# A change to a kernel

A Trainium2 kernel in Tile. Each change is traced through the code before it is run; then its result is given, and at the end why.

## The inputs

From the reference program:

~~~python
kernel_name = 'mk_xattn_seq_d2_seqx_r4_93c8c7'
~~~

The reference program's inputs, by name, type and shape:

~~~text
x: float32 [4, 512, 320]
ctx_768: float32 [4, 1601, 192]
L0_xattn_n1_g: float32 [320]
L0_xattn_n1_b: float32 [320]
L0_xattn_q1: float32 [320, 320]
L0_xattn_k1: float32 [320, 320]
L0_xattn_v1: float32 [320, 320]
L0_xattn_o1_w: float32 [320, 320]
L0_xattn_o1_b: float32 [320]
L0_xattn_n2_g: float32 [320]
L0_xattn_n2_b: float32 [320]
L0_xattn_q2: float32 [320, 320]
L0_xattn_k2: float32 [192, 320]
L0_xattn_v2: float32 [192, 320]
L0_xattn_o2_w: float32 [320, 320]
L0_xattn_o2_b: float32 [320]
L0_xattn_n3_g: float32 [320]
L0_xattn_n3_b: float32 [320]
L0_xattn_ff_w1: float32 [320, 2560]
L0_xattn_ff_b1: float32 [2560]
L0_xattn_ff_w2: float32 [1280, 320]
L0_xattn_ff_b2: float32 [320]
L1_xattn_n1_g: float32 [320]
L1_xattn_n1_b: float32 [320]
L1_xattn_q1: float32 [320, 320]
L1_xattn_k1: float32 [320, 320]
L1_xattn_v1: float32 [320, 320]
L1_xattn_o1_w: float32 [320, 320]
L1_xattn_o1_b: float32 [320]
L1_xattn_n2_g: float32 [320]
L1_xattn_n2_b: float32 [320]
L1_xattn_q2: float32 [320, 320]
L1_xattn_k2: float32 [192, 320]
L1_xattn_v2: float32 [192, 320]
L1_xattn_o2_w: float32 [320, 320]
L1_xattn_o2_b: float32 [320]
L1_xattn_n3_g: float32 [320]
L1_xattn_n3_b: float32 [320]
L1_xattn_ff_w1: float32 [320, 2560]
L1_xattn_ff_b1: float32 [2560]
L1_xattn_ff_w2: float32 [1280, 320]
L1_xattn_ff_b2: float32 [320]
~~~

## The kernel

This version passes the check below. Parts that the changes do not touch are left out, as marked.

~~~python
from collections import deque
from contextlib import ExitStack
import concourse.bass as bass
import concourse.tile as tile
from concourse import mybir
from concourse.masks import make_identity
from concourse._compat import with_exitstack
F32 = mybir.dt.float32
F32R = mybir.dt.float32r
I32 = mybir.dt.int32
AF = mybir.ActivationFunctionType
ALU = mybir.AluOpType
AX = mybir.AxisListType
PSUM = bass.MemoryType.PSUM
B, N, D = 4, 512, 320
S2, CTX = 1601, 192
H, DH = 20, 16
FF = 4 * D
L = 2
EPS = 1e-5
P = 128
NQ = N // P
W = N // 2
G, HG = 5, 4
GD = HG * DH
SLOT = 32
GT = GD // SLOT
VW = DH + 1
NC2 = (S2 + P - 1) // P
DK = [(0, 0, 112), (1, 112, 112), (2, 224, 96)]
CK = [(0, 0, 96), (1, 96, 96)]
KB = CTX // 32
QT = (NC2 - 1) * 32
TAIL = S2 - 4 * QT
PIECE = 140
HALF = (QT + 32) // 2
NHC = FF // P
AHEAD = 8
PARTS = [(0, 2 * HG), (2 * HG, H)]
FK = [(0, 0, P), (1, P, P)]
REST = D - 2 * P
NAMES = (
    "n1_g n1_b q1 k1 v1 o1_w o1_b n2_g n2_b q2 k2 v2 o2_w o2_b n3_g n3_b ff_w1 ff_b1 ff_w2 ff_b2"
).split()
class Pace:
    def __init__(self):
        self.at = {"PE": 0.0, "ACT": 0.0, "DVE": 0.0}
        self.free = [i * 1e-6 for i in range(8)]
        self.ready = [0.0] * 8
        self.bank_of = {}
        self.tiles = {}
        self.mode = None
        self.opens = {}
    def first(self):
        i = min(range(8), key=lambda i: self.free[i])
        assert self.free[i] < 1e8, self.bank_of
        return i
    def give(self, i, t):
        self.bank_of = {n: k for n, k in self.bank_of.items() if k != i}
        self.bank_of[t.tensor.name] = i
        self.opens[i] = self.free[i]
        self.free[i] = 1e9
    def unread(self, t):
        b = self.bank_of[t.tensor.name]
        self.free[b] = self.ready[b]
    def see(self, r):
        i = r.ins
        kind = type(i).__name__
        banks = {self.bank_of.get(x.bass_ap.tensor.name) for x in list(i.ins) + list(i.outs) if hasattr(x, "bass_ap")}
        banks.discard(None)
        sizes = []
        for x in list(i.outs) + list(i.ins):
            if hasattr(x, "bass_ap"):
                n = 1
                for _, k in list(x.ap)[1:]:
                    n *= k
                sizes.append(n)
        if kind == "InstMatmult":
            (b,) = banks
            mode = tuple(i.tile_size or (P, P))
            if mode != self.mode:
                self.at["PE"] = max([self.at["PE"], *self.tiles.values()]) + 0.25
                self.tiles, self.mode = {}, mode
            pos = tuple(i.tile_position or (0, 0))
            self.at["PE"] = max(self.at["PE"], self.opens.get(b, 0.0) + 0.1)
            one = i.ins[0].dtype == F32R
            cost = max(sizes[0] * (1 if one else 4) / 2280, 0.06)
            self.tiles[pos] = max(self.tiles.get(pos, 0.0), self.at["PE"]) + cost
            self.ready[b] = self.tiles[pos]
            return r
        eng = "ACT" if "Activat" in str(i.engine) else "DVE"
        n = max(sizes)
        cost, more, late = (0.112 + n / 1400, 0.16, 0.1) if eng == "ACT" else (0.065 + n / 960, 0.16, 0.17)
        if eng == "DVE" and not banks:
            cost = 0.13 + n / 5900 if "Transpose" in kind else 0.18 + n / 960
        start = max([self.at[eng]] + [self.ready[b] + late for b in banks])
        self.at[eng] = start + cost
        for b in banks:
            self.free[b] = start + cost + more
        return r
def slices(n, k):
    out, at = [], 0
    for i in range(k):
        w = n // k + (i < n % k)
        out.append((at, w))
        at += w
    return out
@with_exitstack
def kernel_body(ctx: ExitStack, tc: tile.TileContext, x, context, ws, out):
    nc = tc.nc
    dma = nc.sync.dma_start
    const = ctx.enter_context(tc.tile_pool(name="const", bufs=1))
    wpool = ctx.enter_context(tc.tile_pool(name="weights", bufs=1))
    one = ctx.enter_context(tc.tile_pool(name="one", bufs=1))
    two = ctx.enter_context(tc.tile_pool(name="two", bufs=2))
    three = ctx.enter_context(tc.tile_pool(name="three", bufs=3))
    dram = ctx.enter_context(tc.tile_pool(name="dram", bufs=1, space=bass.MemoryType.DRAM))
    ps = ctx.enter_context(tc.tile_pool(name="ps", bufs=1, space=PSUM))
    pace_of = Pace()
    see = pace_of.see
    def bank(name, shape=(P, 512)):
        i = pace_of.first()
        t = ps.tile(list(shape), F32, tag=f"bank{i}", name=name)
        pace_of.give(i, t)
        return t
    ctx.enter_context(tc.manual_schedule())
    ident = const.tile([P, P], F32, name="ident")
    make_identity(nc, ident)
    mvs = [const.tile([P, 6, 2], F32, name=f"mv{i}") for i in range(2)]
    for mv in mvs:
        nc.gpsimd.memset(mv[:, NQ:], 1.0)
    columns_of = const.tile([P, NC2 * H * VW + SLOT - VW], F32, name="vals")
    nc.gpsimd.memset(columns_of, 1.0)
    vals = columns_of[:, : NC2 * H * VW].rearrange("p (c h w) -> p c h w", h=H, w=VW)
    nmax = [const.tile([P, (HG + 1) * NQ], F32, name=f"nmax{i}") for i in range(2)]
    for nm in nmax:
        nc.gpsimd.memset(nm[:, HG * NQ :], 0.0)
    kbuf = [const.tile([P, 4 * QT + P], F32, name=f"kT{i}") for i in range(4)]
    qbuf = [const.tile([P, 2, 2, N // 2], F32, name=f"q{i}") for i in range(5)]
    mrows = [const.tile([P, N], F32, name=f"m{i}") for i in range(2)]
    for m in mrows:
        nc.gpsimd.memset(m, 0.0)
    units_of = const.tile([P, P], F32, name="units")
# ... lines 144 to 147 left out
    xrows = [const.tile([P, NQ * D + W3 - D], F32, name=f"x{b}") for b in range(B)]
# ... lines 149 to 152 left out
    def load_x(b):
        src = x[b].rearrange("(c p) d -> p c d", p=P)
        def part(t):
            dma(out=xs[b][:, t], in_=src[:, t])
            loaded[b] = clock["round"] if t == NQ - 1 else 1 << 30
        return [lambda t=t: part(t) for t in range(NQ)]
    wself = wpool.tile([P, 9 * D], F32, name="wself")
    wq1, wk1, wv1 = (wself[:, i * 3 * D : (i + 1) * 3 * D].rearrange("p (k d) -> p k d", d=D) for i in range(3))
    wo = wpool.tile([P, 3, D], F32, name="wo")
    w1 = wpool.tile([P, 2, 2 * FF], F32, name="w1")
# ... lines 163 to 167 left out
    w1r = wpool.tile([P, FF], F32, name="w1r")
    w2 = wpool.tile([P, NHC, D], F32, name="w2")
# ... lines 170 to 177 left out
    own = const.tile([P, 7, N], F32, name="pr")
# ... lines 179 to 185 left out
    def half_place():
        these = outs[at_place["kind"]]
        these.rotate(1)
        return these[0]
    def place():
        these = places[at_place["kind"]]
        at_place["i"] = (at_place["i"] + 1) % len(these)
        return these[at_place["i"]]
    b1 = wpool.tile([P, 2 * NHC], F32, name="b1")
    brow = [wpool.tile([P, D], F32, name=f"brow{i}") for i in range(2)]
    lng = [wpool.tile([P, 3], F32, name=f"lng{i}") for i in range(3)]
    lnb = [wpool.tile([P, 3], F32, name=f"lnb{i}") for i in range(3)]
    loads = deque()
    def now(fs):
        for f in fs:
            f()
    def load_rows(t, w, chunks):
        return [lambda k=k, at=at, n=n: dma(out=t[:n, k, :], in_=w[at : at + n, :]) for k, at, n in chunks]
    def load_columns(t, v, chunks):
        with nc.allow_non_contiguous_dma(reason="a vector's elements go to partitions"):
            for k, at, n in chunks:
                dma(out=t[:n, k : k + 1], in_=v[at : at + n].rearrange("(p o) -> p o", o=1))
    def load_row(t, v):
        dma(out=t, in_=v.rearrange("(o d) -> o d", o=1).to_broadcast([P, D]))
    def load_bias(l, i):
        if i > 2:
            l, i = l + 1, i - 3
        if l < L:
            load_row(brow[(3 * l + i) % 2], ws[l][("o1_b", "o2_b", "ff_b2")[i]])
    def load_norm(l, i):
        for t, v in ((lng[i], ws[l][f"n{i + 1}_g"]), (lnb[i], ws[l][f"n{i + 1}_b"])):
            load_columns(t, v, FK if i == 2 else DK)
            if i == 2:
                for half in range(2):
                    load_columns(t[half * REST :], v, [(2, 2 * P, REST)])
    def load_self(l):
        return [lambda: load_norm(l, 0)] + [
            f for t, n in ((wq1, "q1"), (wk1, "k1"), (wv1, "v1")) for f in load_rows(t, ws[l][n], DK)
        ]
    def load_out(l, name):
        return load_rows(wo, ws[l][name], DK)
    def load_cross(l):
        def quarter(t, n, i):
            dma(out=t[i * 32 : (i + 1) * 32], in_=ws[l][n].rearrange("(k p) d -> p k d", p=32))
        return (
            [lambda: load_norm(l, 1)]
            + load_rows(wq2, ws[l]["q2"], DK)
            + load_rows(wv2, ws[l]["v2"], CK)
            + [lambda t=t, n=n, i=i: quarter(t, n, i) for t, n in ((wk_q, "k2"), (wv_q, "v2")) for i in range(4)]
        )
    def load_ff(l):
        def small():
            load_norm(l, 2)
            with nc.allow_non_contiguous_dma(reason="a vector's elements go to partitions"):
                dma(out=b1, in_=ws[l]["ff_b1"].rearrange("(c p) -> p c", p=P))
        return [small]
    def load_first(l):
        def last_rows(half):
            dma(
                out=w1r[half * REST : (half + 1) * REST, :],
                in_=ws[l]["ff_w1"][2 * P :, half * FF : (half + 1) * FF],
            )
# ... lines 248 to 283 left out
        for kind in ("self", "cross"):
# ... lines 285 to 289 left out
    at = 0
# ... lines 291 to 297 left out
        u.before = attn[i - 1] if i else None
        u.m = (i % (2 * B * G)) % (B * G)
        u.early = u.cross and u.m == 0
# ... lines 301 to 310 left out
    clock = {"round": 0, "credit": 0.0, "lights": 0, "slots": 0, "tiles": None, "beside": True}
    ALIKE = ("project", "early", "proj", "values")
    LIGHT = 0.01
    stage = [0] * B
    start = {"on": True}
    def step_bank(shape, name):
        return bank(name, shape)
    def warm(n):
        ps = step_bank([P, 512], "wps")
        for _ in range(n):
            see(nc.tensor.matmul(ps[:, : 4 * P], lhsT=ident, rhs=fill, start=True, stop=True))
        pace_of.unread(ps)
    def yes():
        return True
    def add(chain, cost, f, due, ready=yes, soon=yes):
        chains[chain].append((cost if isinstance(cost, tuple) else (cost,), due, ready, soon, f))
    def late_by(n):
        if clock["tiles"] is None or sum(chains[n][0][0]) < 0.1:
            return 0
        return 0 if (n in ALIKE) == clock["tiles"] else 3
    def pick(heavy=True):
        heads = [
            (q[0][1] + late_by(n), n)
            for n, q in chains.items()
            if q and (heavy or sum(q[0][0]) < 0.1) and q[0][2]() and q[0][3]() and (q[0][0][0] != LIGHT or clock["lights"] > 0 and (clock["beside"] or q[0][1] <= clock["round"] + 0))
        ]
        return min(heads)[1] if heads else None
    def run(chain):
        costs, _, ready, _, f = chains[chain].popleft()
        assert ready(), chain
        f()
        clock["credit"] -= sum(costs)
    def pace():
        todo = []
        for q in chains.values():
            due = 1 << 30
            for costs, d, *_ in reversed(q):
                due = min(due, d)
                todo.append((due, sum(costs)))
        most = total = 0.0
        for due, cost in sorted(todo):
            total += cost
            most = max(most, total / max(1, due - clock["round"]))
        return most
    def next_cost():
        name = pick()
        return None if name is None else sum(chains[name][0][0])
    def tick():
        clock["round"] += 1
        clock["credit"] = max(-2.0, min(4.0, clock["credit"] + pace()))
    def steps(beside, lights=1):
        tick()
        clock["lights"], clock["slots"] = lights, 4
        clock["tiles"] = True if beside is None else None
        done = 0
        clock["beside"] = beside is not None
        heavy = True
        while True:
            name = pick(heavy)
            if name is None:
                break
            cost = sum(chains[name][0][0])
            if cost >= 0.1:
                share = (2.2, 1.1) if beside else (9.0, 9.0) if beside is False else (0.5, 0.75, 1.5)
                least = cost * share[done] if done < len(share) else 3.0
                if clock["credit"] < (3.0 if beside is False else least):
                    if beside is not None:
                        break
                    heavy = False
                    continue
                done += 1
                clock["beside"] = True
                if clock["tiles"] is not None:
# ... lines 384 to 390 left out
    def until(test, name):
        while not test():
            assert chains[name], name
            run(name)
    def guess_root(var, a=None):
        a, h, y = (
            a if i == 0 and a is not None else two.tile([P, 3, 3], F32, tag=f"root{i}", name=f"root{i}")[:, :, :2]
            for i in range(3)
        )
        z = two.tile([P, 6], F32, tag="root3", name="root3").rearrange("p (a b) -> p a b", b=2)
# ... lines 401 to 404 left out
        ))
        see(nc.vector.tensor_scalar(y.bitcast(I32), z.bitcast(I32), -1, 0x5F3759DF, ALU.mult, ALU.add))
        eng = nc.vector if start["on"] else nc.gpsimd
        eng.tensor_scalar(h, a, -0.5, None, ALU.mult)
        return h, y, z
    def better_root(h, y, z):
        eng = nc.vector if start["on"] else nc.gpsimd
        eng.tensor_tensor(z, y, y, ALU.mult)
        eng.tensor_tensor(z, z, h, ALU.mult)
        if start["on"]:
            eng.scalar_tensor_tensor(y, z, 1.5, y, ALU.add, ALU.mult)
            return
        eng.tensor_scalar(z, z, 1.5, None, ALU.add)
        eng.tensor_tensor(y, y, z, ALU.mult)
    hn_used = []
    readers = []
    def may_overwrite():
        return len(readers) < 2 or readers[-2]()
    def add_norm(l, b, i, put, done, due):
        xb = xs[b]
        s = {}
        def stats(t):
            if t == 0:
                hn_used.append(b)
                mvs.reverse()
                s["mv"] = mvs[0]
            if t == 0:
                s["plain"] = start["on"]
            if s["plain"]:
                st = three.tile([P, 6], F32, tag="st6", name="st6")
                see(nc.vector.bn_stats(st, xb[:, t, :]))
                see(nc.vector.bn_aggr(s["mv"][:, t, :], st))
                return
            if t == 0:
                s["st"] = two.tile([P, NQ, 6], F32, tag="st24", name="st24")
            see(nc.vector.bn_stats(s["st"][:, t, :], xb[:, t, :]))
        def join():
            s["round"] = -1
            if s["plain"]:
                return
            st, mv = s["st"], s["mv"]
            apart = two.tile([P, NQ], F32, tag="apart", name="apart")
            mean, var = mv[:, :NQ, 0], mv[:, :NQ, 1]
            nc.gpsimd.tensor_tensor(apart, st[:, :, 1], st[:, :, 4], ALU.subtract)
            nc.gpsimd.tensor_tensor(mean, st[:, :, 1], st[:, :, 4], ALU.add)
            nc.gpsimd.tensor_tensor(var, st[:, :, 2], st[:, :, 5], ALU.add)
            nc.gpsimd.tensor_tensor(apart, apart, apart, ALU.mult)
            nc.gpsimd.tensor_scalar(mean, mean, 0.5, None, ALU.mult)
            nc.gpsimd.tensor_scalar(apart, apart, 0.25, None, ALU.mult)
            nc.gpsimd.tensor_scalar(var, var, 1.0 / D, None, ALU.mult)
            nc.gpsimd.tensor_tensor(var, var, apart, ALU.add)
            s["a"] = two.tile([P, 3, 3], F32, tag="root0", name="root0")[:, :, :2]
            nc.gpsimd.tensor_scalar(s["a"], mv[:, :, 1], EPS, None, ALU.add)
            s["round"] = clock["round"]
        def root(step):
            if step == 0:
                s["root"] = guess_root(s["mv"][:, :, 1]) if s["plain"] else guess_root(None, s["a"])
                s["rstd"] = [s["root"][1][:, t // 2, t % 2 : t % 2 + 1] for t in range(NQ)]
            for _ in range(step + 1):
                better_root(*s["root"])
            s["round"] = clock["round"]
        first = i < 2 and b == 0 or i == 0 and (b == 1 or l == 0)
        groups_of = DK if i < 2 else FK + [(2, 2 * P, REST)]
        def normalise(t):
            if t == 0:
                s["turned"] = one.tile([P, 11 * NQ * SLOT], F32, tag="hn", name="hn")
            if first:
                to = s["turned"][:, t * D : (t + 1) * D]
            else:
                s["row"] = one.tile([P, D], F32, tag="row", name="row")
                to = s["row"]
            see(nc.vector.tensor_scalar(
                to, xb[:, t, :], s["mv"][:, t, 0:1], s["rstd"][t], ALU.subtract, ALU.mult,
            ))
            if first and not start["on"]:
                nc.gpsimd.tensor_tensor(xb[:, t, :], xb[:, t, :], brow[(3 * l + i) % 2], ALU.add)
            s["round"] = clock["round"]
        def turn_squares(t):
            blocks = s["turned"].rearrange("p (b t r) -> p b t r", t=NQ, r=SLOT)
            for k, at, n in groups_of:
                nb = (n + SLOT - 1) // SLOT
                see(nc.vector.transpose(
                    blocks[:, 4 * k : 4 * k + nb, t, :],
                    s["row"][:, at : at + nb * SLOT].rearrange("p (b r) -> p b r", r=SLOT),
                ))
            nc.gpsimd.tensor_tensor(xb[:, t, :], xb[:, t, :], brow[(3 * l + i) % 2], ALU.add)
            s["round"] = clock["round"]
        def send(j):
            if j == 0:
                s["hT"] = two.tile([P, 3, N], F32, tag="hT", name="hT")
                readers.append(done)
            nk = sum(n > j * SLOT for _, _, n in groups_of)
            for a in range(P // SLOT):
                rows = slice(a * SLOT, (a + 1) * SLOT)
                to = slice(j * SLOT, (j + 1) * SLOT)
                blocks = s["turned"].rearrange("p (b w) -> p b w", w=P)
                dma(out=s["hT"][to, :nk, a * P : (a + 1) * P], in_=blocks[rows, j : j + 4 * nk - 3 : 4, :])
                if i == 2 and j < 2:
                    to = slice(REST + j * SLOT, REST + (j + 1) * SLOT)
                    dma(out=s["hT"][to, 2, a * P : (a + 1) * P], in_=blocks[rows, 8 + j, :])
            if j == 3:
                hn_used.pop()
            s["round"] = clock["round"]
        def scale(k, n):
            n += REST if n == REST else 0
            hT = s["hT"][:n, k, :]
            see(nc.scalar.activation(hT, hT, AF.Identity, bias=lnb[i][:n, k : k + 1], scale=lng[i][:n, k : k + 1]))
            if k == 2:
                put(s["hT"])
        def turn(k, at, n):
            if k == 0:
                s["hT"] = two.tile([P, 3, N], F32, tag="hT", name="hT")
                readers.append(done)
            ps = step_bank([P, N], "hps")
            tokens = ps.rearrange("p (a t r) -> p t a r", t=NQ, r=SLOT)
            for t in range(NQ):
                see(nc.tensor.transpose(tokens[:n, t], s["turned"][:, t * D + at : t * D + at + n], ident))
            if k == 1 and start["on"]:
                see(nc.vector.tensor_scalar(
                    s["hT"][:n, k, :], ps[:n, :],
                    lng[i][:n, k : k + 1], lnb[i][:n, k : k + 1], ALU.mult, ALU.add,
                ))
            else:
                see(nc.scalar.activation(
                    s["hT"][:n, k, :], ps[:n, :], AF.Identity,
                    bias=lnb[i][:n, k : k + 1], scale=lng[i][:n, k : k + 1],
                ))
            if k == 2:
                hn_used.pop()
                put(s["hT"])
        for t in range(NQ):
            add(
                "norm", LIGHT, lambda t=t: stats(t), due - 28 + t,
                (lambda: stage[b] == 3 * l + i and not hn_used and b in loaded) if t == 0 else yes,
                (lambda: b == 0 or clock["round"] >= loaded[b] + 5) if t == 0 else yes,
            )
        add("norm", 0.0, join, due - 24)
        for step in range(2):
            add(
                "norm", 0.0 if step else LIGHT, lambda step=step: root(step), due - 24 + step, yes,
                lambda: clock["round"] > s["round"],
            )
        for t in range(NQ):
            add(
                "norm", LIGHT, lambda t=t: normalise(t), due - 20 + t, yes,
                (lambda: clock["round"] >= s["round"] + 1) if t == 0 else yes,
            )
            if not first:
                add("norm", LIGHT, lambda t=t: turn_squares(t), due - 20 + t)
        if first:
            for k, at, n in groups_of:
                add(
                    "norm", 0.58, lambda k=k, at=at, n=n: turn(k, at, n), due - 6 + 2 * k,
                    may_overwrite if k == 0 else yes, lambda: clock["round"] >= s["round"] + 1,
                )
            return
        for j in range(0, 4, 2):
            add(
                "norm", 0.0, lambda j=j: (send(j), send(j + 1)), due - 15 + j,
                may_overwrite if j == 0 else yes,
                lambda j=j: clock["round"] >= s["round"] + (1 if j == 0 else 0),
            )
        rest = 6 if i < 2 else 20 if b == 0 else 4
        for order, (k, _, n) in enumerate(groups_of):
            add(
                "norm", LIGHT, lambda k=k, n=n: scale(k, n), due - 6 + 2 * order, yes,
                lambda: clock["round"] >= s["round"] + rest,
            )
    CGRP = [(c0, min(2, NC2 - c0)) for c0 in range(0, NC2, 2)]
    ctx_in = {}
    def load_context(b, i):
        c0, n = CGRP[i]
        t = ctx_room[i % 2]
        rows = min(S2, (c0 + n) * P) - c0 * P
        full = rows // P
        if full:
            dma(
                out=t[:, :full, :],
                in_=context[b, c0 * P : (c0 + full) * P, :].rearrange("(c p) d -> p c d", p=P),
            )
        if rows % P:
            see(nc.vector.memset(t[rows % P // SLOT * SLOT :, full, :], 0.0))
            dma(out=t[: rows % P, full, :], in_=context[b, (c0 + full) * P : S2, :])
        ctx_in[b, i] = t, clock["round"]
    saved = [dram.tile([P, KB, QT + 32], F32, name=f"ctxT{b}") for b in range(B)]
    saved_tail = [dram.tile([CK[0][2], 2, TAIL], F32, name=f"tail{b}") for b in range(B)]
    outs_of = [dram.tile([G, P, N], F32, name=f"outs{b}") for b in range(B)]
    one_over = [dram.tile([H, N], F32, name=f"over{b}") for b in range(B)]
    def add_context(l, b, put, due, free):
        s = {}
        def tiles():
            s["cT"] = one.tile([P, KB, QT + 32], F32, tag="ctxT", name="ctxT")
            s["tail"] = one.tile([CK[0][2], 2, TAIL], F32, tag="tail", name="tail")
        def later(n):
            return lambda: clock["round"] >= s["round"] + n
        def load(k):
            if k == 0:
                tiles()
                dma(out=s["tail"], in_=saved_tail[b])
            dma(out=s["cT"][:, k : k + 2, :], in_=saved[b][:, k : k + 2, :])
            s["round"] = clock["round"]
        def save(k):
            dma(out=saved[b][:, k, :], in_=s["cT"][:, k, :])
            s["round"] = clock["round"]
        if l:
            for k in range(0, KB, 2):
                add("context", 0.0, lambda k=k: load(k), due - 14 + k, free if k == 0 else yes, later(2) if k else yes)
            add("context", 0.0, lambda: put(s), due - 2, yes, later(4))
            return
        def turn(i):
            if i == 0:
                tiles()
            c0, n = CGRP[i]
            t, _ = ctx_in.pop((b, i))
            for c in range(n):
                at = (c0 + c) * 32
                see(nc.vector.transpose(s["cT"][:, :, at : at + 32], t[:, c, :]))
            if i + 2 < len(CGRP):
                load_context(b, i + 2)
            if i + 1 == len(CGRP):
                s["last"] = t
        def tail():
            ps = step_bank([P, 2, P], "cps")
            for k, at, w in CK:
                see(nc.tensor.transpose(ps[:w, k, :TAIL], s["last"][:TAIL, 0, at : at + w], ident[:TAIL, :TAIL]))
            w = CK[0][2]
            see(nc.scalar.copy(s["tail"], ps[:w, :, :TAIL]))
            s["round"] = clock["round"]
            put(s)
        for i in range(len(CGRP)):
            add(
                "context", LIGHT, lambda i=i: turn(i), due - 2 * (len(CGRP) - i), free if i == 0 else yes,
                lambda i=i: clock["round"] >= ctx_in[b, i][1] + 4,
            )
        add("context", 0.3, tail, due)
        add("context", 0.0, lambda: dma(out=saved_tail[b], in_=s["tail"]), due, yes, later(2))
        for k in range(KB):
            add("context", 0.0, lambda k=k: save(k), due, yes, later(2))
    def lead(u):
        if u.i == 0:
            return 0
        return units[u.i - (AHEAD - 1 if u.early else 2 if u.m == 0 else 1)].start
    def tiles_of(n):
        return [(f, min(SLOT, n - f)) for f in range(0, n, SLOT)]
    held = {"open": 0}
    def split(x, high):
        eng = nc.vector if start["on"] else nc.gpsimd
        eng.tensor_scalar(high.bitcast(F32R), x, 1.0, None, ALU.mult)
        eng.tensor_tensor(x, x, high, ALU.subtract)
    def rows_of(t, s):
        return t.rearrange("(r s) n -> s r n", s=2)[s]
# ... lines 656 to 658 left out
    def room(kind):
        n = asked[kind] - 2
        return n < 0 or len(sent[kind]) > n and clock["round"] >= sent[kind][n] + 3
    def empty(kind, left):
        while len(groups[kind]) > left:
            g = groups[kind].popleft()
            while g:
                g.popleft()()
    def stages(kind="stage"):
        empty(kind, 1)
        asked[kind] += 1
        if kind == "kstage":
            kstage.reverse()
            return kstage[0]
        if start["on"]:
            t = mine[6 - asked[kind]].rearrange("p (e n) -> p e n", e=2)
        else:
            t = two.tile([P, 2, N // 2], F32, tag="stage", name="stage")
        return [t[:, e] for e in range(2)] + [t]
    def slots_soon(us, fs, name, kind="stage"):
        fs = list(fs)
        done = fs.pop()
        def last():
            done()
            sent[kind].append(clock["round"])
            for u in us:
                setattr(u, name, -9 if start["on"] else clock["round"])
        group = deque(fs + [last])
        groups[kind].append(group)
        for u in us:
            u.slots.append(group)
        if start["on"]:
            empty(kind, 0)
        for _ in tuple(group):
            add("slots", 0.0, lambda: group and group.popleft()(), clock["round"] + 3, yes, ready_at(clock["round"] + 2))
    def ready_at(r):
        return lambda: clock["slots"] > 0 and clock["round"] >= r
    def add_proj(u):
        wq, wk = wq2 if u.cross else wq1, wk1
        chain = "early" if u.early else "proj"
        due = lead(u) - (6 if u.cross else 10)
        keys_due, apart = (
# ... lines 701 to 711 left out
        first = units[u.i - u.g]
        if u.g == 0:
            last = units[u.before.i - u.before.g] if u.before else None
            def free():
                return last is None or last.made["kv" if last.cross else "k"] == G and last.vmade[1] == last.nch
            if u.cross and not u.early:
                add_context(u.l, u.b, lambda s: u.own.update(kv=s["cT"], tail=s["tail"]), keys_due - 3 * apart - 2, free)
            def hold_context():
                until(lambda: "kv" in u.own, "context")
                u.kvT = u.own["kv"]
            def hold():
                until(lambda: "h" in u.own, "norm")
                u.hT = u.own["h"]
                if not u.cross:
                    u.kvT = u.own["h"]
# ... lines 727 to 753 left out
            def move(i):
                queue = (nc.sync, nc.scalar)[i] if start["on"] else nc.sync
                rows = both[i * GD : (i + 1) * GD].rearrange("r e (o n) -> r o (e n)", o=1)
                queue.dma_start(
                    out=u.qbuf[:, i].rearrange("p e n -> p (e n)"),
                    in_=rows.to_broadcast([GD, 2, N]),
                )
# ... lines 761 to 778 left out
            def move(i):
                queue = (nc.sync, nc.scalar)[i] if start["on"] else nc.sync
                queue.dma_start(
                    out=u.kT[:, u.k0 + i * w : u.k0 + (i + 1) * w],
                    in_=both[i * GD : (i + 1) * GD],
                )
# ... lines 785 to 815 left out
            def move(v, at, n, where, tail):
                part = both[where : where + GD, :, :, :n]
                if tail:
                    to = v.kT[:, 4 * QT :].rearrange("p (a w) -> p a w", a=4)
                    dma(out=to, in_=part[:, :, :, QT - at :])
                    return
                full = v.kT[:, : 4 * QT].rearrange("p (a w) -> p a w", a=4)
                w = min(n, QT - at)
                dma(out=full[:, :, at : at + w], in_=part[:, :, :, :w])
# ... lines 825 to 834 left out
        def unread():
            return u.n < 4 or u.early or attn[u.n - 4].scored == attn[u.n - 4].nch
        def free():
            return all(v.other is None or v.other.scored == v.other.nch for v in mates or [u])
        def add_queries():
            if u.g == 0 and u.cross:
                add(chain, 0.0, hold, due - 4, yes, lambda: "h" in u.own)
            for part in range(parts):
                add(chain, (0.05 + 0.427 / parts,) * 3, lambda part=part: queries(part), units[u.i - 4].start if u.early else due - 2, unread)
# ... lines 844 to 897 left out
            def free(c, user=user):
                return u.kvT is not None and (user is None or user.valued > min(c, user.nch - 1))
# ... lines 900 to 909 left out
    def max_pairs(u):
        full = u.nkeys // 512
        rest = u.nkeys - full * 512
# ... lines 913 to 915 left out
        u.pm = two.tile([P, NQ, HG, ns], F32, tag="pm", name="pm") if ns > 1 else None
        def passes(heads, outs, t, keys):
            def one_pass(e):
                for j, out in zip(heads, outs):
                    rows = slice(j * SLOT, (j + 1) * SLOT)
                    see(nc.tensor.matmul(
                        out,
                        lhsT=u.q[rows, t // 2, e, t % 2 * P : (t % 2 + 1) * P].bitcast(F32R),
                        rhs=u.kT[rows, keys].bitcast(F32R),
                        start=(e == 0),
                        stop=(e == 1),
                    ))
            return [lambda e=e: one_pass(e) for e in range(2)]
        def full_two(heads, t, s):
            pss = [bank("sps") for _ in heads]
            if ns == 1:
                to = u.nm.rearrange("p (j t) -> p j t", t=NQ)[:, :, t]
            else:
                to = u.pm[:, t, :, s]
            def reduce():
                for j, ps in zip(heads, pss):
                    see(nc.vector.tensor_reduce(to[:, j : j + 1], ps, AX.X, ALU.max, negate=(ns == 1)))
            keys = slice(u.k0 + s * 512, u.k0 + (s + 1) * 512)
            return passes(heads, pss, t, keys), reduce
# ... lines 940 to 949 left out
            def reduce():
                for j, ps in zip(heads, pss):
                    see(nc.vector.tensor_reduce(
                        u.pm[:, :, j, full], ps[:, : NQ * w].rearrange("p (t w) -> p t w", w=w), AX.X, ALU.max
                    ))
# ... lines 955 to 963 left out
    def max_reduce(u):
        if u.pm is not None:
            see(nc.vector.tensor_reduce(
                u.nm.rearrange("p (j t) -> p t j", t=NQ), u.pm, AX.X, ALU.max, negate=True
            ))
    def max_end(u):
        room = two.tile([P, SLOT + 2 * NQ], F32, tag="nm2", name="nm2")
        both = room[:, :SLOT]
        turned = two.tile([P, SLOT], F32, tag="turned", name="turned")
# ... lines 973 to 978 left out
        to = u.mrow.rearrange("(n s) (t i r) -> s i n t r", s=DH, t=NQ, r=SLOT)[0]
# ... lines 980 to 982 left out
    def add_finish(u):
        now = clock["round"]
        def turn():
            dma(out=outs_of[u.b][u.g], in_=u.o)
            if u.g == G - 1:
                divide()
        def divide():
            s = {"round": clock["round"]}
            room = one.tile([P, N], F32, tag="oturn", name="oturn")
            w = N // 4
            rows = outs_of[u.b].rearrange("g (j s) n -> (g j) s n", s=SLOT)
            def then(n, f, cost=0.0, ready=yes):
                def g():
                    f()
                    s["round"] = clock["round"]
                add("over", cost, g, now - 20, ready, lambda: clock["round"] >= s["round"] + n)
            def load(k, at, n):
                if k == 0:
                    held["open"] += 1
                    s["aT"] = one.tile([P, 3, N], F32, tag="aT", name="aT")
                dma(out=s["aT"][:n, k, :], in_=rows[at // DH : (at + n) // DH, :DH, :])
            def times(k, n):
                nc.gpsimd.tensor_tensor(s["aT"][:n, k, :], s["aT"][:n, k, :], room[:n], ALU.mult)
            def spread(k, at, n):
                dma(
                    out=room[:n],
                    in_=one_over[u.b][at // DH : (at + n) // DH].rearrange("h (o n) -> h o n", o=1).to_broadcast(
                        [n // DH, DH, N]
                    ),
                )
# ... lines 1013 to 1036 left out
        def end(aT):
            now = clock["round"]
            apart = (u.nch, u.nch // 2) if u.m < B * G - 1 else (1, 0)
            for t in range(NQ):
                for part in range(2):
                    add(
                        "project", (0.317,) * 3, lambda t=t, part=part: project(aT, t, part),
                        now + 6 + apart[0] * t + apart[1] * part, yes, lambda: clock["round"] >= now + 3,
                    )
            add("project", 0.0, done, now + 6 + u.nch * NQ)
        def done():
            held["open"] -= 1
            after(u)
        add("divide", 0.0, turn, now - 20, yes, lambda: clock["round"] >= now + 3)
    late = []
    def flush():
        for f in late:
            f()
        late.clear()
    def round_of(scores, maxima, turn=False):
        todo = [f() for f in scores] + [f() for f in maxima]
        order = []
        for k, (passes, _) in enumerate(todo):
            at = 2 if turn and k >= len(scores) else 0
            for f in passes:
                order.append((at, k, len(order), f))
                at += 1 if len(passes) == 8 or len(passes) == 5 and f is not passes[-1] else 2
        for *_, f in sorted(order, key=lambda x: x[:3]):
            f()
        for _, then in todo:
            then()
    def main(u, give, nxt):
# ... lines 1069 to 1071 left out
        def score(n, j):
            h, cs = u.parts[n]
            r = min(P, u.nkeys - cs[0] * P)
            rows = slice(j * SLOT, (j + 1) * SLOT)
            st = bank("st")
            if h is None:
                rhs = [u.q[rows, :, e] for e in range(2)]
                less = u.mrow[rows, :]
                to = [st[:r, :]]
                whole = st[:r, :]
            else:
                rhs = [u.q[rows, h, e] for e in range(2)]
                less = u.mrow[rows, h * W : (h + 1) * W].rearrange("p (o n) -> p o n", o=1).to_broadcast([SLOT, 2, W])
                to = [st[:r, i * W : (i + 1) * W] for i in range(2)]
                whole = st[:r, :].rearrange("p (o n) -> p o n", o=2)
            def product(e, i):
                at = u.k0 + u.cols[cs[i]]
                see(nc.tensor.matmul(
                    to[i], lhsT=u.kT[rows, at : at + r].bitcast(F32R), rhs=rhs[e].bitcast(F32R), start=(e == 0 and i == 0), stop=False
                ))
            def less_maximum():
                see(nc.tensor.matmul(
                    whole,
                    lhsT=units_of[rows, :r].bitcast(F32R),
                    rhs=less.bitcast(F32R),
                    start=False,
                    stop=True,
                ))
            def exponential():
                p = place()
                see(nc.scalar.activation(p[:r], st[:r], AF.Exp))
                pr[n, j] = p
            return [lambda e=e, i=i: product(e, i) for e in range(2) for i in range(len(cs))] + [less_maximum], exponential
        last = nxt is None or nxt.kind == "ff"
        def values(n):
            h, cs = u.parts[n]
# ... lines 1108 to 1113 left out
            for i, c in enumerate(cs):
                for j in range(HG):
                    head = (c * H + u.g * HG + j) * VW
                    see(nc.tensor.matmul(
                        ps[j * SLOT : (j + 1) * SLOT, :w],
                        lhsT=columns_of[:r, head : head + SLOT],
# ... lines 1120 to 1127 left out
            if n == 0:
                u.o = three.tile([P, N], F32, tag="o", name="o")
            to, ps = u.o[:, at : at + w], ps[:, :w]
            if cs[0] == 0:
                see((nc.vector.tensor_copy if last else nc.scalar.copy)(to, ps))
            elif last:
                see(nc.vector.tensor_tensor(to, ps, to, ALU.add))
            else:
                vo = place() if h is None else half_place()
                see(nc.scalar.copy(vo, ps))
                nc.gpsimd.tensor_tensor(to, to, vo, ALU.add)
            if n == len(u.parts) - 1:
                add_finish(u)
        for c in range(u.nch):
# ... lines 1142 to 1152 left out
            u.scored = c + 1
            if extra:
                round_of([], extra[0])
            flush()
            late.append(lambda c=c: values(c))
            steps(None, 1 if extra or c == u.nch - 1 else 3)
            for i, e in enumerate(extra[1:]):
                if i and next_cost() is not None:
                    run(pick())
                round_of([], e)
            if not last and c == u.nch - 3:
                max_reduce(nxt)
                max_end(nxt)
            if loads:
                loads.popleft()()
    ff_read = []
    norms = deque(u for u in units if u.g == 0)
    def add_norms(i):
        while norms and norms[0].i <= i + ((2 if norms[0].b else 4) if norms[0].kind == "ff" else AHEAD + 1 if norms[0].early else 6):
            u = norms.popleft()
            if u.kind == "ff":
                add_norm(u.l, u.b, 2, lambda t, u=u: setattr(u, "hT", t), lambda u=u: u in ff_read, u.start - (4 if u.b else 50))
            else:
                def done(u=u):
                    return u.made["q"] == G and (u.cross or u.made["k"] == G and u.vmade[1] == u.nch)
                due = lead(u) - 10
                add_norm(u.l, u.b, int(u.cross), lambda t, u=u: u.own.update(h=t), done, due)
    def ff_main(u, give, nxt):
        done = 0
        def beside(room, n):
            nonlocal done
            if room:
                for extra in give(done, True)[1]:
                    round_of([], extra)
            done += n
            if done == u.steps - 1 and nxt is not None and nxt.kind != "ff":
                max_reduce(nxt)
                max_end(nxt)
            steps(True)
            for _ in range(n - 1):
                steps(False)
        hc = one.tile([P, 5, N], F32, tag="ctxT", name="hid")
        hid = [hc[:, i, :] for i in range(5)]
        def full(c, pss, ahead):
            for i, ps in enumerate(pss):
                for k, at, n in FK:
                    see(nc.tensor.matmul(
                        ps,
                        lhsT=w1[:, k, i * FF + c * P : i * FF + (c + 1) * P],
                        rhs=u.hT[:, k, :].rearrange("p (a t r) -> p t a r", t=NQ, r=SLOT),
                        start=ahead and k == 0,
                        stop=not ahead and k == 1,
                    ))
        def rests(c, pss, ahead):
            for e in range(2):
                for i, ps in enumerate(pss[e]):
                    rows = slice(i * REST, (i + 1) * REST)
                    see(nc.tensor.matmul(
                        ps,
                        lhsT=w1r[rows, (c + e) * P : (c + e + 1) * P],
                        rhs=u.hT[rows, 2, :].rearrange("p (a t r) -> p t a r", t=NQ, r=SLOT),
                        start=ahead,
                        stop=not ahead,
                    ))
        def gate(c, pss):
            gl = mine[5 + c % 2]
            see(nc.scalar.activation(gl, pss[1], AF.Gelu, bias=b1[:, NHC + c : NHC + c + 1]))
            if c >= len(hid):
                hid.append(mine[c - 5])
            see(nc.vector.scalar_tensor_tensor(hid[c], pss[0], b1[:, c : c + 1], gl, ALU.add, ALU.mult))
        def banks():
            return [[bank("fps"), bank("fps")] for e in range(2)]
        pss = None
        for c in range(0, NHC, 2):
# ... lines 1227 to 1230 left out
            for e in range(2):
                if e or ahead:
                    beside(ahead and not e, 2)
                full(c + e, pss[e], not ahead)
# ... lines 1235 to 1240 left out
            for e in range(2):
                gate(c + e, these[e])
        ff_read.append(u)
        for t in range(NQ):
            ps = bank("yps")
            for c in range(NHC):
                see(nc.tensor.matmul(
                    ps[:, :D],
                    lhsT=hid[c][:, t * P : (t + 1) * P],
# ... lines 1250 to 1254 left out
            if u.l == L - 1:
                dma(out=out[u.b, t * P : (t + 1) * P, :], in_=xs[u.b][:, t, :])
            beside(True, 1)
        after(u)
    EARLY = 7
    def before(u):
        if u.kind == "cross" and u.g == 1 and u.b + 1 < B or u.kind == "self" and u.m == EARLY - 2:
            b = u.b + 1 if u.cross else 0
            if u.l == 0:
                load_context(b, 0)
                load_context(b, 1)
        if u.kind == "ff" and u.b == 0 and u.l + 1 < L:
            loads.extend(load_self(u.l + 1))
        if u.kind == "cross" and u.m == B * G - 1:
            loads.extend(load_first(u.l))
        if u.kind == "self" and u.m == EARLY:
            add_context(u.l, 0, lambda s: units[u.i - u.m + B * G].own.update(kv=s["cT"], tail=s["tail"]), u.start + 36, yes)
    def after(u):
        stage[u.b] += 1
        if u.b == B - 1:
            load_bias(u.l, ("self", "cross", "ff").index(u.kind) + 2)
            if u.kind == "self":
                loads.extend(load_out(u.l, "o2_w"))
            if u.kind == "cross" and u.l + 1 < L:
                loads.extend(load_out(u.l + 1, "o1_w"))
            if u.l + 1 < L:
                if u.kind == "ff":
                    loads.extend(load_cross(u.l + 1))
                    loads.extend(load_ff(u.l + 1))
    def left(v):
        return sum(map(len, v.pairs))
    def at_hand(v):
        return not (v.qwhen is None or v.kwhen is None) and clock["round"] >= max(v.qwhen, v.kwhen) + 3
    def at_once(v):
        chain = "early" if v.early else "proj"
        until(lambda: v.q is not None and v.keyed, chain)
        for group in v.slots:
            while group:
                group.popleft()()
# ... lines 1294 to 1355 left out
    first = units[0]
    first.pairs = max_pairs(first)
# ... lines 1358 to 1372 left out
    for _ in range(4):
# ... lines 1374 to 1393 left out
_INS = ["x", "ctx_768"] + [f"L{l}_xattn_{n}" for l in range(L) for n in NAMES]
def kernel(**inputs):
# ... lines 1396 to 1402 left out
    for name in _INS:
        a = _np.ascontiguousarray(inputs[name])
        arrays[f"in_{name}_dram"] = a
        args[name] = nc.dram_tensor(
            f"in_{name}_dram", a.shape, _mybir.dt.from_np(a.dtype), kind="ExternalInput"
        ).ap()
    y = nc.dram_tensor("out_0_dram", (B, N, D), F32, kind="ExternalOutput").ap()
# ... lines 1410 to 1415 left out
~~~

## The check

Each version is built for the chip and then run in the instruction-level simulator with its race detector on. The run must end, and the outputs must be finite and agree with the reference within bounds. A version can fail by a data race, a semaphore race, a deadlock, NaN or inf, wrong values, a read of memory that it has not written, or a refusal by the build. The simulator fills memory that was never written with NaN and refuses most reads of bytes that still belong to an earlier tile. Tile gives a tile its slot at its first write; tiles of one tag take their slots in the order in which the code first writes them, while other ready work may be reordered; a deadlock over slots is found when the kernel is built. The race detector takes semaphore waits and drains, with what follows from them, as order. Queue order serves between TensorE's matmuls and transposes, except in the row-tile case below; on another engine it does not order a compute instruction's write after an earlier compute instruction's read, whatever the distance. It also counts as data races, when nothing orders them, two engines on one PSUM bank and 32-partition quadrant, reads included; two matmuls from different row tiles of one tiling mode into one bank and quadrant; and two Pool instructions in which different Q7 cores both read or both write the same 16 partitions, the cores being counted from each operand's start partition. A wait on an engine's compute instruction covers its earlier compute instructions. Most reads of SBUF or PSUM bytes last written under another tensor's name are refused, padding included.

## Change 1, to the kernel above

~~~diff
--- before.py
+++ after.py
@@ -463,19 +463,20 @@
             for _ in range(step + 1):
                 better_root(*s["root"])
             s["round"] = clock["round"]
-        first = i < 2 and b == 0 or i == 0 and (b == 1 or l == 0)
+        first = not (i == 2 and b == 1 or i == 0 and b == 0 and l > 0)
         groups_of = DK if i < 2 else FK + [(2, 2 * P, REST)]
         def normalise(t):
             if t == 0:
-                s["turned"] = one.tile([P, 11 * NQ * SLOT], F32, tag="hn", name="hn")
+                s["turned"] = one.tile([P, NQ * (D + REST)], F32, tag="hn", name="hn")
             if first:
-                to = s["turned"][:, t * D : (t + 1) * D]
+                to = s["turned"][:, t * (D + REST) : (t + 1) * (D + REST)]
             else:
                 s["row"] = one.tile([P, D], F32, tag="row", name="row")
                 to = s["row"]
-            see(nc.vector.tensor_scalar(
-                to, xb[:, t, :], s["mv"][:, t, 0:1], s["rstd"][t], ALU.subtract, ALU.mult,
-            ))
+            for n, m, at in ((0, D, 0), (D, REST, D - REST))[: 1 + (first and i == 2)]:
+                see(nc.vector.tensor_scalar(
+                    to[:, n : n + m], xb[:, t, at : at + m], s["mv"][:, t, 0:1], s["rstd"][t], ALU.subtract, ALU.mult,
+                ))
             if first and not start["on"]:
                 nc.gpsimd.tensor_tensor(xb[:, t, :], xb[:, t, :], brow[(3 * l + i) % 2], ALU.add)
             s["round"] = clock["round"]
@@ -489,21 +490,24 @@
                 ))
             nc.gpsimd.tensor_tensor(xb[:, t, :], xb[:, t, :], brow[(3 * l + i) % 2], ALU.add)
             s["round"] = clock["round"]
-        def send(j):
-            if j == 0:
-                s["hT"] = two.tile([P, 3, N], F32, tag="hT", name="hT")
-                readers.append(done)
-            nk = sum(n > j * SLOT for _, _, n in groups_of)
+        def send():
+            to = columns[b].rearrange("b p a w -> a p b w")
+            blocks = s["turned"].rearrange("p (b w) -> p b w", w=P)
+            nb = 11 if i < 2 else 10
             for a in range(P // SLOT):
-                rows = slice(a * SLOT, (a + 1) * SLOT)
-                to = slice(j * SLOT, (j + 1) * SLOT)
-                blocks = s["turned"].rearrange("p (b w) -> p b w", w=P)
-                dma(out=s["hT"][to, :nk, a * P : (a + 1) * P], in_=blocks[rows, j : j + 4 * nk - 3 : 4, :])
-                if i == 2 and j < 2:
-                    to = slice(REST + j * SLOT, REST + (j + 1) * SLOT)
-                    dma(out=s["hT"][to, 2, a * P : (a + 1) * P], in_=blocks[rows, 8 + j, :])
-            if j == 3:
-                hn_used.pop()
+                dma(out=to[a, :, :nb, :], in_=blocks[a * SLOT : (a + 1) * SLOT, :nb, :])
+            hn_used.pop()
+            s["round"] = clock["round"]
+        def receive():
+            s["hT"] = two.tile([P, 3, N], F32, tag="hT", name="hT")
+            readers.append(done)
+            rows = columns[b].rearrange("b p a w -> (b p) (a w)")
+            dma(out=s["hT"][:, :2, :], in_=rows[: 2 * P].rearrange("(k p) w -> p k w", p=P))
+            if i < 2:
+                dma(out=s["hT"][: 3 * SLOT, 2, :], in_=rows[2 * P : 2 * P + 3 * SLOT])
+            else:
+                for to in range(0, 2 * REST, REST):
+                    dma(out=s["hT"][to : to + REST, 2, :], in_=rows[2 * P : 2 * P + REST])
             s["round"] = clock["round"]
         def scale(k, n):
             n += REST if n == REST else 0
@@ -516,9 +520,10 @@
                 s["hT"] = two.tile([P, 3, N], F32, tag="hT", name="hT")
                 readers.append(done)
             ps = step_bank([P, N], "hps")
+            n += REST if n == REST else 0
             tokens = ps.rearrange("p (a t r) -> p t a r", t=NQ, r=SLOT)
             for t in range(NQ):
-                see(nc.tensor.transpose(tokens[:n, t], s["turned"][:, t * D + at : t * D + at + n], ident))
+                see(nc.tensor.transpose(tokens[:n, t], s["turned"][:, t * (D + REST) + at : t * (D + REST) + at + n], ident))
             if k == 1 and start["on"]:
                 see(nc.vector.tensor_scalar(
                     s["hT"][:n, k, :], ps[:n, :],
@@ -558,17 +563,12 @@
                     may_overwrite if k == 0 else yes, lambda: clock["round"] >= s["round"] + 1,
                 )
             return
-        for j in range(0, 4, 2):
-            add(
-                "norm", 0.0, lambda j=j: (send(j), send(j + 1)), due - 15 + j,
-                may_overwrite if j == 0 else yes,
-                lambda j=j: clock["round"] >= s["round"] + (1 if j == 0 else 0),
-            )
-        rest = 6 if i < 2 else 20 if b == 0 else 4
+        add("norm", 0.0, send, due - 15, yes, lambda: clock["round"] >= s["round"] + 1)
+        add("norm", 0.0, receive, due - 14, may_overwrite, lambda: clock["round"] >= s["round"] + 2)
         for order, (k, _, n) in enumerate(groups_of):
             add(
                 "norm", LIGHT, lambda k=k, n=n: scale(k, n), due - 6 + 2 * order, yes,
-                lambda: clock["round"] >= s["round"] + rest,
+                lambda: clock["round"] >= s["round"] + 3,
             )
     CGRP = [(c0, min(2, NC2 - c0)) for c0 in range(0, NC2, 2)]
     ctx_in = {}
@@ -589,6 +589,7 @@
     saved = [dram.tile([P, KB, QT + 32], F32, name=f"ctxT{b}") for b in range(B)]
     saved_tail = [dram.tile([CK[0][2], 2, TAIL], F32, name=f"tail{b}") for b in range(B)]
     outs_of = [dram.tile([G, P, N], F32, name=f"outs{b}") for b in range(B)]
+    columns = [dram.tile([12, SLOT, P // SLOT, P], F32, name=f"columns{b}") for b in range(B)]
     one_over = [dram.tile([H, N], F32, name=f"over{b}") for b in range(B)]
     def add_context(l, b, put, due, free):
         s = {}
@@ -1168,10 +1169,10 @@
     ff_read = []
     norms = deque(u for u in units if u.g == 0)
     def add_norms(i):
-        while norms and norms[0].i <= i + ((2 if norms[0].b else 4) if norms[0].kind == "ff" else AHEAD + 1 if norms[0].early else 6):
+        while norms and norms[0].i <= i + (2 if norms[0].kind == "ff" else AHEAD + 1 if norms[0].early else 6):
             u = norms.popleft()
             if u.kind == "ff":
-                add_norm(u.l, u.b, 2, lambda t, u=u: setattr(u, "hT", t), lambda u=u: u in ff_read, u.start - (4 if u.b else 50))
+                add_norm(u.l, u.b, 2, lambda t, u=u: setattr(u, "hT", t), lambda u=u: u in ff_read, u.start - 4)
             else:
                 def done(u=u):
                     return u.made["q"] == G and (u.cross or u.made["k"] == G and u.vmade[1] == u.nch)
~~~

### Trace

**Step 1. The diff, hunk by hunk.**
- `first`: now false only for `i == 2, b == 1` and for `i == 0, b == 0, l > 0`.
- `normalise`: tag `hn` goes from 1408 to 1536 floats a row; stride per `t` is 384 instead of 320; a second `tensor_scalar` for `first and i == 2`.
- `send`/`receive`: direct SBUF to SBUF DMAs are replaced by SBUF to DRAM `columns[b]`, then DRAM to `hT`; `hT` and `readers.append` move to `receive`.
- `turn`: `n` 64 becomes 128, stride 384; one PSUM bank.
- Chain entries: `send` has no ready test, `receive` has `may_overwrite`; `scale` waits 3 rounds.
- New DRAM tiles `columns{b}`, `[12, 32, 4, 128]`, four of them.
- `add_norms`: feed-forward norms are added 2 units ahead, due at `u.start - 4`.

**Step 2. Who takes which path.** B is 4, L is 2. DRAM is used by (l=0, i=2, b=1), (l=1, i=0, b=0) and (l=1, i=2, b=1). All other norms transpose on TensorE, including `i == 2` for b = 0, 2, 3. `columns[2]` and `columns[3]` are never accessed, so nothing waits on them.

**Step 3. The extra copy in `normalise`.** The slice is `[: 1 + (first and i == 2)]`, that is 1 or 2 pairs. With 2: t=0 writes columns 0..319 from features 0..319, then 320..383 from features 256..319. t=3 writes 1152..1471 and 1472..1535; the tile ends at 1536. Both read `xb` before the Pool add of `brow`, which is traced after them. For the row form, `to[:, 0:320]` is exactly `row`. Inside the loop `at` and `n` are local to `normalise`, so the later closures keep theirs.

**Step 4. Does `turn` read unwritten columns?** For `i < 2` the groups end at 112, 224 and 320, so columns 320..383 of each `t` stay unread. For `i == 2`: k=0 reads 0..127, k=1 128..255, k=2 has n = 64 + 64 = 128 and reads 256..383, all written in step 3. `n == REST` cannot hold for 112 or 96. The output `tokens[:128, t]` is `[128, 4, 32]`, 128 elements for 128 tokens. Four values of t fill 512 fp32, one 2 KiB bank. The transposes do not accumulate on one another: their columns are disjoint, so clearing the written bits loses nothing, as the Trainium skill's PSUM page describes.

**Step 5. Are the duplicated rows what the consumer wants?** `rests` reads `u.hT[rows, 2]` at partitions 0..63 and 64..127 with `w1r` rows split the same way. `turn` k=2 yields features 256..319 on both halves. The scale `lng[2][:128, 2:3]` is loaded on both by `load_columns(t[half * REST :], ...)`. Layout in the free dimension is `(a t r)`, the one `rests` and `full` rearrange. The values agree.

**Step 6. The block transposes with the wider `hn`.** `"p (b t r)"` now gives 1536 / 128 = 12 blocks. DK writes blocks 0..3, 4..7, 8..10; FK plus rest writes 0..3, 4..7, 8..9. `send` reads `nb` = 11 or 10 blocks, precisely those. Block 11 is unread padding.

**Step 7. DRAM layout.** The destination `to[a, :, :nb, :]` is `[32, nb, 128]`; the source `blocks[a * 32 : a * 32 + 32, :nb, :]` has the same shape, partitions in dim 0 only. Element (block B, c, a, w) lands in `columns[b][B, c, a, w]`. Read as rows, that is row 32B + c, column 128a + w. The earlier code put block j + 4k at partitions 32j of chunk k, column 128a: row 128k + 32j + c. `rows[: 2 * P]` with `(k p)` gives chunk k, partition p, the same. The third chunk takes rows 256..351 (blocks 8..10) for `i < 2`, or 256..319 twice for `i == 2`. Each read row is written by all four a, each with 128 columns. `scale` touches at most 112, 112, 96 or 128 partitions, all written.

**Step 8. Is the DRAM read ordered after the four writes?** The skill's DMA page says a shared queue does not order two DMAs; only a completion wait does. `send` and `receive` both go through a tile of the `dram` pool, as `saved` and `outs_of` do, and Tile tracks RAW by access and adds the waits. `receive` follows `send` in the FIFO chain, so the read is traced after the writes. The second use of `columns[1]` a layer later is a WAR/WAW on the same tile, tracked likewise.

**Step 9. Can `hn` or `hT` be taken too soon?** `send` pops `hn_used`; the next `stats` stands behind `receive` and three `scale` entries in the same deque. The next `hn` tile is first written after the last reader is traced. `hT` has two slots: `receive` carries `may_overwrite`, tested by `assert ready()` also under `until`. For self l=1 b=0, `readers[-2]` is the norm of feed-forward b=2, released by `ff_read.append` in its main, before feed-forward b=3 starts. The gate is the one the former `turn` had. The reads of the old slot are therefore already in program order.

**Step 10. Does the later feed-forward norm meet a rewritten parameter?** For b=0 it is added at cross b=3, g=3. `brow[(3l+2)%2]` is loaded after self b=3 and next replaced after feed-forward b=3. `lng[2]` is replaced by `load_ff(l + 1)` in the same `after`. Both outlive the norms. `stage[0] == 3l + 2` is long true. Whether `ff_main`'s caller waits for `u.hT` is in left-out lines; b = 1 to 3 already had this lead of 2 units and `start - 4`.

**Step 11. Banks while feed-forward runs.** `turn` now runs beside `fps` banks. It opens one bank and its ACT read frees it within one call. `first()` asserts a free one. Up to four `fps` banks are visible per `banks()` call; whether eight can be open during `beside` lies in left-out lines. Heavy projection steps already take a bank through the same `steps`, which needs the same free bank. The pace model gives tags only; the real waits are Tile's.

**Step 12. Space.** `hn` grows by 128 × 4 = 512 bytes a partition. The visible tiles come to nearly 208 KiB against about 208 usable, but `W3` is in a left-out line, so no exact total can be formed. This remains the open point against a build.

**Step 13. Operands.** `tensor_scalar` in SBUF with fp32 pointer scalars, fp32 transposes of 128 × 128 into PSUM, and ACT reading 128 partitions are all legal forms. The new DMAs neither cast nor touch PSUM, and their last dims are contiguous.

**Step 14. Weighing.** No printed line gives a fault. The riskiest new access is the `receive` read of `columns[b]` after four strided writes; it is closed by the `dram.tile` tracking and by `send` preceding `receive` in one chain, with coverage counted in step 7. What is left is 512 bytes of SBUF and the bank count in unseen lines. The forecast is that the version passes.

Verdict before the run: it passes the check (chance of passing: 80 in 100).

### Result

The version passed the check.

## Why change 1 passed

A near version read memory that it had not written, or went out of bounds:

~~~text
RuntimeError: Attempt to read data for sbuf tensor hT_24999 (id: 333) accessed memory that's potentially conflicting with
  - hT_14780 (line 519, id: 255)
~~~

From that version to this one:

~~~diff
--- before.py
+++ after.py
@@ -464,17 +464,18 @@
                 better_root(*s["root"])
             s["round"] = clock["round"]
-        first = not (i == 0 and b == 0 and l > 0)
+        first = not (i == 2 and b == 1 or i == 0 and b == 0 and l > 0)
         groups_of = DK if i < 2 else FK + [(2, 2 * P, REST)]
         def normalise(t):
             if t == 0:
-                s["turned"] = one.tile([P, 11 * NQ * SLOT], F32, tag="hn", name="hn")
+                s["turned"] = one.tile([P, NQ * (D + REST)], F32, tag="hn", name="hn")
             if first:
-                to = s["turned"][:, t * D : (t + 1) * D]
+                to = s["turned"][:, t * (D + REST) : (t + 1) * (D + REST)]
             else:
                 s["row"] = one.tile([P, D], F32, tag="row", name="row")
                 to = s["row"]
-            see(nc.vector.tensor_scalar(
-                to, xb[:, t, :], s["mv"][:, t, 0:1], s["rstd"][t], ALU.subtract, ALU.mult,
-            ))
+            for n, m, at in ((0, D, 0), (D, REST, D - REST))[: 1 + (first and i == 2)]:
+                see(nc.vector.tensor_scalar(
+                    to[:, n : n + m], xb[:, t, at : at + m], s["mv"][:, t, 0:1], s["rstd"][t], ALU.subtract, ALU.mult,
+                ))
             if first and not start["on"]:
                 nc.gpsimd.tensor_tensor(xb[:, t, :], xb[:, t, :], brow[(3 * l + i) % 2], ALU.add)
@@ -520,7 +521,8 @@
                 readers.append(done)
             ps = step_bank([P, N], "hps")
+            n += REST if n == REST else 0
             tokens = ps.rearrange("p (a t r) -> p t a r", t=NQ, r=SLOT)
             for t in range(NQ):
-                see(nc.tensor.transpose(tokens[:n, t], s["turned"][:, t * D + at : t * D + at + n], ident))
+                see(nc.tensor.transpose(tokens[:n, t], s["turned"][:, t * (D + REST) + at : t * (D + REST) + at + n], ident))
             if k == 1 and start["on"]:
                 see(nc.vector.tensor_scalar(
~~~

The easiest place to break was chunk 2 of `hT` for the feed-forward norm, where `rests` reads partitions 0..63 and 64..127. In the kernel before change 1, `first` was never true for `i == 2`, and `send` filled the upper half with its second DMA to `REST + j * SLOT`.

Change 1 sends `i == 2` for b = 0, 2 and 3 through `turn`. The extra `tensor_scalar` copies features 256..319 to columns 320..383 of each 384-wide row. `n += REST if n == REST else 0` makes `n` 128, so transpose and activation fill all 128 partitions. On the DRAM path, `receive` loads the same 64 rows twice.

The near version took every `i == 2` norm through `turn` with `n` = 64 and no copy, so partitions 64..127 of chunk 2 stayed unwritten in the new tile. The refused read of `hT_24999` against `hT_14780` fits that: part of the upper rows still belonged to an older `hT` tile. The reader is likely the `rests` matmul; the message names no instruction. The deciding rule, from the stated check and the message, is that the simulator refuses most reads of bytes last written under another tile's name. That version's result on a chip was not run; the weight rows would multiply stale values.

The trace in hindsight. Steps 3 to 5 decided it: columns 320..383 are written, `turn` covers 128 partitions, and `rests` reads both halves.

Step 14 ranked the `columns[b]` read as riskiest, while the near version broke in the upper half of `hT`, which step 5 had closed. Steps 10 (the wait for `u.hT`), 11 (open banks) and 12 (the space total) rested on left-out lines; step 9 also assumed the unit order. The pass settles that the build finds room and that the bank chooser's assertion holds.

To carry over. When a norm is moved from a DMA path to a transpose path, list every partition its consumers read, duplicated halves included, and find the new write of each in the same tile.
